# A change to a kernel

A Trainium2 kernel in raw Bass. Each change is traced through the code before it is run; then its result is given, and at the end why.

## The inputs

From the reference program:

~~~python
kernel_name = 'mk_dlrm_tower_d1_rec_r8_ea4f64'
~~~

The reference program's inputs, by name, type and shape:

~~~text
dense_ctx: float32 [1024, 16]
ids: int32 [1024, 32]
tbl_0: float32 [1000, 16]
tbl_1: float32 [12500, 16]
tbl_2: float32 [125000, 16]
tbl_3: float32 [12500, 16]
tbl_4: float32 [125000, 16]
tbl_5: float32 [1250, 16]
tbl_6: float32 [1000, 16]
tbl_7: float32 [1000, 16]
tbl_8: float32 [1250, 16]
tbl_9: float32 [125000, 16]
tbl_10: float32 [1000, 16]
tbl_11: float32 [12500, 16]
tbl_12: float32 [125000, 16]
tbl_13: float32 [125000, 16]
tbl_14: float32 [1000, 16]
tbl_15: float32 [1250, 16]
tbl_16: float32 [125000, 16]
tbl_17: float32 [12500, 16]
tbl_18: float32 [125000, 16]
tbl_19: float32 [12500, 16]
tbl_20: float32 [1000, 16]
tbl_21: float32 [12500, 16]
tbl_22: float32 [125000, 16]
tbl_23: float32 [125000, 16]
tbl_24: float32 [125000, 16]
tbl_25: float32 [1000, 16]
tbl_26: float32 [125000, 16]
tbl_27: float32 [1000, 16]
tbl_28: float32 [1250, 16]
tbl_29: float32 [1000, 16]
tbl_30: float32 [125000, 16]
tbl_31: float32 [12500, 16]
W_top1: float32 [208, 512]
b_top1: float32 [512]
W_top2: float32 [512, 256]
b_top2: float32 [256]
W_top3: float32 [256, 1]
L0_rec_W0: float32 [32, 32, 64]
L0_rec_W1: float32 [32, 64, 64]
L0_rec_W2: float32 [32, 64, 64]
~~~

## The kernel

This version passes the check below. Parts that the changes do not touch are left out, as marked.

~~~python
from contextlib import ExitStack
import concourse.bass as bass
from concourse import mybir
F32 = mybir.dt.float32
I32 = mybir.dt.int32
U32 = mybir.dt.uint32
ALU = mybir.AluOpType
RELU = mybir.ActivationFunctionType.Relu
SQUARE = mybir.ActivationFunctionType.Square
AX_X = mybir.AxisListType.X
B, M, D = 1024, 32, 16
K = 64
Q = 4
CHUNK = 512
PAIR = 2 * CHUNK
NP = B * D // PAIR
BP = PAIR // D
BC = CHUNK // D
GPP = BP // Q
T = M // Q
ST = 4
XT = 2
QB = 2
RING = 4
POOL_RING = 2
M_BUFS = 3
POOL_FROM = 3
POOL_TWICE = 29
COPIED = 3
FIRST_RUN = 16
BURST = 4
WARM_FROM = 10
WARM = 5
SUMS_ONLY = (0, 2)
F1, F2 = 512, 256
NCTX = 16
SLOTS = [(1, 0), (2, 0), (1, 1)]
for _p in range(2, NP):
    SLOTS += [(1, _p), (2, _p - 1)]
SLOTS += [(2, NP - 1)]
NS = len(SLOTS)
SLOT_OF = {s: i for i, s in enumerate(SLOTS)}
def pool_units(i):
    return 2 if i >= POOL_TWICE else 1 if i >= POOL_FROM else 0
def v0_units(i):
    return T // 2 - pool_units(i)
UNIT_BASE = [0]
for _i in range(NS):
    UNIT_BASE.append(UNIT_BASE[-1] + v0_units(_i) + 4)
def sums_of(p):
    return ST if p in SUMS_ONLY else QB
def sums_to(p):
    return sum(sums_of(_p) for _p in range(1, p))
def rows_to(p):
    return p + 1 - sum(_p <= p for _p in SUMS_ONLY)
def sums_at(i):
    return (2, 4) if i == POOL_FROM else (1, 4)
def order(i):
    if i == 0:
        return [(v, u) for u in range(4) for v in range(2)]
    return [(0, u) for u in range(v0_units(i))] + [(1, u) for u in range(4)]
POOL_SEQ = []
for _i in range(POOL_FROM, NS):
    POOL_SEQ += [("u", _i, _k) for _k in range(pool_units(_i))]
    if SLOTS[_i][0] == 1 and SLOTS[_i][1] + 1 < NP:
        POOL_SEQ.append(("x", SLOTS[_i][1] + 1))
POOL_AT = {s: i for i, s in enumerate(POOL_SEQ)}
def pool_last(i):
    return POOL_AT[("u", i, pool_units(i) - 1)]
def build(nc, ids, limits, tables, wa, wb, wd, sel, early, copies, w1, w2, wt1, bt1, wt2, bt2, wt3, dense, out):
    ctx = ExitStack()
    with ctx:
        def sb(name, shape, dt=F32):
            return ctx.enter_context(nc.sbuf_tensor(name, shape, dt))
        def pb(name, shape):
            return ctx.enter_context(nc.psum_tensor(name, shape, F32))
        def sem(name):
            return ctx.enter_context(nc.semaphore(name))
        x0_dram = nc.dram_tensor("x0_scratch", [NP, 2 * M, PAIR], F32).ap()
        ids_sb = sb("ids_sb", [128, NP * GPP], I32)
        lim_sb = sb("lim_sb", [128, 2])
        rows_sb = sb("rows_sb", [128, NP * GPP], U32)
        gath = [sb(f"gath{i}", [128, GPP, D]) for i in range(2)]
        x0c = [sb(f"x0c{i}", [2 * M, CHUNK]) for i in range(2)]
        x_rep = sb("x_rep", [128, PAIR])
        x_rot = sb("x_rot", [128, XT, PAIR])
        xsq = sb("xsq", [128, CHUNK])
        sums_sq = sb("sums_sq", [128, QB, PAIR])
        m_rep = sb("m_rep", [128, M_BUFS * T, PAIR])
        wa_sb = sb("wa_sb", [128, ST, K])
        wb_sb = sb("wb_sb", [128, ST, K])
        w0_sb = sb("w0_sb", [128, ST, K])
        wd_sb = sb("wd_sb", [128, K])
        wdiag_sb = sb("wdiag_sb", [128, K])
        sel_sb = sb("sel_sb", [128, QB, 128])
        w_sb = [None, sb("w1_sb", [128, 2, T, K]), sb("w2_sb", [128, 2, T, K])]
        b1_sb = sb("b1_sb", [128, F1 // 128])
        b2_sb = sb("b2_sb", [128, F2 // 128])
# ... lines 99 to 101 left out
        xb = [sb(f"xb{i}", [128, PAIR]) for i in range(2)]
        prod = sb("prod", [128, RING, 2, PAIR])
        prod_pool = sb("prod_pool", [128, POOL_RING, 2, PAIR])
        unread = sb("unread", [128, T // 2, K])
        early_sb = xb[0][:, 0:(XT + ST) * 128]
        sel0_sb = early_sb[:, 0:XT * 128].rearrange("p (t n) -> p t n", n=128)
        selt_sb = early_sb[:, XT * 128:(XT + ST) * 128].rearrange("p (t n) -> p t n", n=128)
        half_sb = xb[0][:, (XT + ST) * 128:(XT + ST) * 128 + XT * K].rearrange("p (t k) -> p t k", k=K)
        wdiag0_sb = xb[0][:, PAIR - K:PAIR]
        copies_sb = xb[1][:, 0:2 * 128].rearrange("p (v n) -> p v n", n=128)
        spare = (NP - 3) % M_BUFS * T
        z01 = m_rep[:, spare, :]
# ... lines 114 to 121 left out
        acc1 = pb("acc1", [128, CHUNK])
        trio = pb("trio", [128, 3 * CHUNK])
        thirds = [trio[:, CHUNK * n:CHUNK * n + CHUNK] for n in range(3)]
        def end_of(p):
            return 0 if p % 2 else 2
        def pair_sum(p):
            first = 1 if p == 1 or end_of(p) == 0 else 0
            return trio[:, CHUNK * first:CHUNK * first + PAIR]
        def acc_of(l, p):
            if l == 1 or (l, p) == (0, 1):
                return acc1[:, :]
            return thirds[0 if (l, p) == (0, 0) else end_of(p) if l == 0 else end_of(p + 1)]
# ... lines 134 to 145 left out
        diag_ready = sem("diag_ready")
        gathered = [sem(f"gathered{i}") for i in range(2)]
        first_gathered = sem("first_gathered")
        x0_stored = sem("x0_stored")
        x0c_in = [sem(f"x0c_in{i}") for i in range(2)]
        x_in = sem("x_in")
        m_in = [[sem(f"m_in{i}_{j}") for j in range(T // 2)] for i in range(M_BUFS)]
        sums_ready = sem("sums_ready")
        sq_ready = sem("sq_ready")
        first_sums = sem("first_sums")
        first_sq = sem("first_sq")
        diag_half = sem("diag_half")
        early_x = sem("early_x")
        xsq_ready = sem("xsq_ready")
        l0_done = sem("l0_done")
        rep0_ready = sem("rep0_ready")
        rep1_ready = sem("rep1_ready")
        xb_ready = sem("xb_ready")
# ... lines 164 to 166 left out
        pool_ready = sem("pool_ready")
        pool_used = sem("pool_used")
        state_ready = [sem(f"state_ready{l}") for l in range(3)]
# ... lines 170 to 175 left out
        out_done = sem("out_done")
        def after(eng, s, count):
            if count > 0:
                eng.wait_ge(s, count)
        def m_tiles(p, t, n):
            first = p % M_BUFS * T + t
            return m_rep[:, first:first + n, :]
        def m_loaded(eng, p, j):
            eng.wait_ge(m_in[p % M_BUFS][j], 16 * (p // M_BUFS + 1))
        def x_multiplied(eng, p):
            if p == 1:
                eng.wait_ge(early_x, 1)
            else:
                eng.wait_ge(pool_ready, POOL_AT[("x", p)] + 1)
        def gathered_all(eng, p):
            if p == 0:
                eng.wait_ge(first_gathered, 16 * WARM_FROM)
            eng.wait_ge(gathered[p % 2], 16 * (GPP * (p // 2 + 1) - (WARM_FROM if p % 2 == 0 else 0)))
        def store(eng, p, again):
            row = x0_dram[p, M * again:M * again + 1, :]
            dst = bass.AP(row.tensor, row.offset, [[PAIR // Q, Q], [PAIR, M], [1, PAIR // Q]])
            eng.dma_start(dst, gath[p % 2][:, :, :].rearrange("r g d -> r (g d)")).then_inc(x0_stored, 16)
        def x0c_loaded(eng, p):
            eng.wait_ge(x0c_in[p % 2], 64 + 32 * ((p - 1) // 2))
        def load_gathered(eng, p):
            rows = gath[p % 2][:, :, :].rearrange("r g d -> r (g d)")
            for q in range(Q):
                at = M * (q // 2), PAIR // Q * (q % 2)
                eng.dma_start(x0c[p % 2][at[0]:at[0] + M, at[1]:at[1] + PAIR // Q],
                              rows[M * q:M * q + M, :]).then_inc(x0c_in[p % 2], 16)
        def first_squares(second, half):
            tiles = sums_sq[:, :, :] if second else prod_pool[:, 0]
            return tiles[:, :, CHUNK * half:CHUNK * half + CHUNK].rearrange("p t (b c) -> p b t c", b=2)
        def by_block(sums):
            return sums[:, :].rearrange("p (b t c) -> p b t c", b=2, t=2)
        def slot_read(eng, i):
            eng.wait_ge(unit_ready, UNIT_BASE[i + 1])
            if i >= POOL_FROM:
                eng.wait_ge(pool_ready, pool_last(i) + 1)
        block = ctx.enter_context(nc.Block())
        @block.sync
        def _(sp):
            sp.dma_start(ids_sb[:, :], ids).then_inc(ids_in, 16)
            sp.dma_start(lim_sb[:, :], limits).then_inc(ids_in, 16)
            for p in range(NP):
                gathered_all(sp, p)
                if p in (1, 2):
                    load_gathered(sp, p)
                store(sp, p, 0)
                if p > 0:
                    store(sp, p, 1)
                sp.wait_ge(x0_stored, 32 * (p + 1))
                if p > 2:
                    sp.wait_ge(l0_done, p - 1)
                    for a in range(2):
                        sp.dma_start(x0c[p % 2][M * a:M * a + M, :],
                                     x0_dram[p, 0:M, CHUNK * a:CHUNK * a + CHUNK]).then_inc(x0c_in[p % 2], 16)
                if p not in SUMS_ONLY:
                    if p > 1:
                        x_multiplied(sp, p - 2 if p - 1 in SUMS_ONLY else p - 1)
                    row = x0_dram[p, 0:1, :]
                    src = bass.AP(row.tensor, row.offset, [[PAIR, M], [0, Q], [1, PAIR]])
                    sp.dma_start(x_rep[:, :], src).then_inc(x_in, 16)
                    for t in range(XT):
                        row = x0_dram[p, 1 + Q * t:2 + Q * t, :]
                        src = bass.AP(row.tensor, row.offset, [[PAIR, M], [PAIR, Q], [1, PAIR]])
                        sp.dma_start(x_rot[:, t, :], src).then_inc(x_in, 16)
                if p >= M_BUFS:
                    slot_read(sp, SLOT_OF[(2, p - M_BUFS)])
                for j in range(T // 2):
                    row = x0_dram[p, 2 * j:2 * j + 1, :]
                    src = bass.AP(row.tensor, row.offset, [[PAIR, M], [0, Q], [1, 2 * PAIR]])
                    sp.dma_start(m_tiles(p, 2 * j, 2), src).then_inc(m_in[p % M_BUFS][j], 16)
            slot_read(sp, SLOT_OF[(2, NP - 3)])
            for src, dst in ((wt1[0:2 * K, :], wt1a), (wt1[2 * K:3 * K + NCTX, :], wt1b), (wt2, wt2_sb), (wt3, wt3_sb[:, :, :]),
                             (bt1, b1_sb[:, :]), (bt2, b2_sb[:, :]), (dense, z2c[K:K + NCTX, :])):
                sp.dma_start(dst, src).then_inc(top_in, 16)
            for half in range(2):
                ps = slice(NP // 2 * half, NP // 2 * half + NP // 2)
                for l, dst in ((0, z01[0:K, :]), (1, z01[K:2 * K, :]), (2, z2c[0:K, :])):
                    sp.wait_ge(z_ready[l], ps.stop)
                    v = dst.rearrange("k (p a b) -> k p a b", a=2, b=BC)
                    for a in range(2):
                        sp.dma_start(v[:, ps, a, :], z_sb[l][K * a:K * a + K, ps, :]).then_inc(z_in[half], 16)
            sp.wait_ge(y_ready, 1)
            sp.dma_start(out.rearrange("(j c) one -> j (c one)", j=Q), y_sb[0:128:M, :]).then_inc(out_done, 16)
            sp.wait_ge(out_done, 16)
        @block.gpsimd
        def _(pool):
            def gather(first, count):
                for n in range(first, min(first + count, NP * GPP)):
                    p, g = n // GPP, n % GPP
                    if g == 0:
                        after(pool, x0_stored, 32 * (p - 1))
                        if p in (3, 4):
                            pool.wait_ge(x0c_in[p % 2], 16 * Q)
                    pool.indirect_dma_start(
                        out=gath[p % 2][:, g, :], out_offset=None, in_=tables,
                        in_offset=bass.IndirectOffsetOnAxis(ap=rows_sb[:, n:n + 1], axis=0),
                    ).then_inc(first_gathered if n < WARM_FROM else gathered[p % 2], 16)
            def product(at, in0, in1):
                if at < POOL_RING:
                    pool.wait_ge(l0_done, at + 2)
                else:
                    pool.wait_ge(pool_used, at - POOL_RING + 1)
                nc.gpsimd.tensor_tensor(prod_pool[:, at % POOL_RING], in0, in1[:, None, :].to_broadcast([128, 2, PAIR]),
                                        ALU.mult).then_inc(pool_ready, 1)
            def layer0_product(p):
                pool.wait_ge(x_in, 16 * (1 + XT) * rows_to(p))
                product(POOL_AT[("x", p)], x_rot[:, :, :], x_rep)
            def units(i):
                l, p = SLOTS[i]
                pool.wait_ge(xb_ready, i - POOL_FROM + 1)
                for k in range(pool_units(i)):
                    u = v0_units(i) + k
                    m_loaded(pool, p, u)
                    product(POOL_AT[("u", i, k)], m_tiles(p, 2 * u, 2), xb[i % 2])
            pool.wait_ge(rows_ready, 1)
            gather(0, FIRST_RUN)
            pool.wait_ge(first_sq, 1)
            gather(FIRST_RUN, BURST)
            pool.wait_ge(l0_done, 1)
            pool.wait_ge(w1_in, 16)
            ahead = 4 * GPP + BURST
            for k, n in enumerate(range(FIRST_RUN + BURST, ahead, BURST)):
                gather(n, BURST)
                after(pool, burst_out, k)
                nc.gpsimd.tensor_tensor(unread[:, :, :], w_sb[1][:, 0, 0:T // 2, :], w_sb[1][:, 1, 0:T // 2, :],
                                        ALU.mult).then_inc(burst_out, 1)
            for i in range(POOL_FROM, NS):
                l, p = SLOTS[i]
                if l == 1:
                    gather(ahead, 4)
                    units(i)
                    if p + 1 < NP:
                        layer0_product(p + 1)
                    gather(ahead + 4, 2)
                    ahead += 6
                else:
                    gather(ahead, 5)
                    units(i)
                    gather(ahead + 5, 5)
                    ahead += 10
        @block.vector
        def _(dve):
            dve.wait_ge(ids_in, 32)
            nc.vector.tensor_scalar(rows_sb[:, :], ids_sb[:, :], lim_sb[:, 0:1], lim_sb[:, 1:2],
                                    ALU.min, ALU.add).then_inc(rows_ready, 1)
            dve.wait_ge(w0_in, 5 * 16)
            nc.vector.tensor_tensor(w0_sb[:, 0:XT, :], wa_sb[:, 0:XT, :], wb_sb[:, 0:XT, :], ALU.add)
            nc.vector.tensor_tensor(wa_sb[:, XT:ST, :], wa_sb[:, XT:ST, :], wb_sb[:, XT:ST, :], ALU.add).then_inc(w0_summed, 1)
            dve.wait_ge(w0_summed, 1)
            nc.vector.tensor_scalar(half_sb, w0_sb[:, 0:XT, :], 0.5, None, ALU.mult)
            nc.vector.tensor_scalar(w0_sb[:, XT:ST, :], wa_sb[:, XT:ST, :], 0.5, None, ALU.mult).then_inc(w0_ready, 1)
            dve.wait_ge(diag_summed, 1)
            nc.vector.tensor_tensor(wdiag_sb[:, :], wd_sb[:, :], acc1[:, 0:K], ALU.subtract).then_inc(diag_taken, 1)
            dve.wait_ge(diag_taken, 1)
            nc.vector.tensor_tensor(wdiag0_sb, wdiag_sb[:, :], thirds[2][:, 0:K], ALU.subtract).then_inc(diag_ready, 1)
            def unit(number, in0, in1):
                after(dve, unit_used, number - RING + 1)
                nc.vector.tensor_tensor(prod[:, number % RING], in0, in1[:, None, :].to_broadcast([128, 2, PAIR]),
                                        ALU.mult).then_inc(unit_ready, 1)
            def unit_by_tile(number, in0, in1):
                dve.wait_ge(unit_used, number - RING + 1)
                for k in range(2):
                    nc.vector.tensor_tensor(prod[:, number % RING, k], in0[:, k], in1[:, :], ALU.mult).then_inc((tile_ready, unit_ready)[k], 1)
            def sum_d(l, p):
                dve.wait_ge(state_ready[l], p + 1)
                nc.vector.tensor_reduce(out=z_sb[l][:, p, :], in_=state[l][:, :].rearrange("k (b d) -> k b d", d=D),
                                        op=ALU.add, axis=AX_X).then_inc(z_ready[l], 1)
            for i, (l, p) in enumerate(SLOTS):
                base, nv = UNIT_BASE[i], v0_units(i)
                if i >= POOL_FROM:
                    dve.wait_ge(xb_ready, i - POOL_FROM + 1)
                else:
                    dve.wait_ge(rep0_ready, i + 1)
                for n, (v, u) in enumerate(order(i)):
                    if (v, u) == (1, 0):
                        dve.wait_ge(rep1_ready, i + 1)
                    m_loaded(dve, p, u)
                    (unit_by_tile if (i, n) == (0, 7) else unit)(base + n, m_tiles(p, 2 * u, 2), rep[v])
                    if (i, n) == (1, 4):
                        dve.wait_ge(x_in, 16 * (1 + XT))
                        nc.vector.tensor_tensor(prod_pool[:, 0], x_rot[:, :, :], x_rep[:, None, :].to_broadcast([128, XT, PAIR]),
                                                ALU.mult).then_inc(early_x, 1)
                    if (v, u) == (0, 1) and l == 1 and p < 3:
                        sum_d(0, p)
                    if (v, u) == ((1, 1) if p == 2 else (0, 1)) and l == 1 and p > 0:
                        sum_d(1, p - 1)
                    if (v, u) == (1, 0) and l == 2 and 0 < p < NP - 2:
                        sum_d(0, p + 2)
                    if (v, u) == ((0, 1) if i == NS - 2 else (1, 1)) and l == 2 and p > 0:
                        sum_d(2, p - 1)
                    if (v, u) == (0, 1) and i == NS - 1:
                        sum_d(1, NP - 1)
            sum_d(2, NP - 1)
        @block.scalar
        def _(act):
# ... lines 374 to 377 left out
            def relu_state(l, p):
                after(act, z_ready[l], p)
                if l < 2 and p > 0:
                    act.wait_ge(rep1_ready, SLOT_OF[(l + 1, p - 1)] + 1)
                nc.scalar.activation(state[l][:, :], acc_of(l, p), RELU).then_inc(state_ready[l], 1)
            def relu_slot(i):
                act.wait_ge(unit_used, UNIT_BASE[i + 1])
                if i >= POOL_FROM:
                    act.wait_ge(pool_used, pool_last(i) + 1)
                relu_state(*SLOTS[i])
            def relu0(p):
                act.wait_ge(l0_done, p + 1)
                relu_state(0, p)
            def square_x(p):
                x0c_loaded(act, p)
                act.wait_ge(l0_done, p)
                nc.scalar.activation(xsq[2 * M:4 * M, :], x0c[p % 2][:, :], SQUARE).then_inc(xsq_ready, 1)
            def square(p, n):
                act.wait_ge(sums_ready, sums_to(p) + n + 1)
                act.wait_ge(l0_done, p)
                t = n if p in SUMS_ONLY else XT + n
                dst = prod_pool[:, p - 1, t, :] if t < XT else sums_sq[:, t - XT, :]
                nc.scalar.activation(dst, pair_sum(p), SQUARE).then_inc(sq_ready, 1)
            def replicate(i, v, chunks=2):
                l, p = SLOTS[i]
                act.wait_ge(state_ready[l - 1], p + 1)
                for a in range(chunks):
                    for q in range(Q):
                        last = nc.scalar.copy(rep[v][M * q:M * q + M, CHUNK * a:CHUNK * a + CHUNK],
                                              state[l - 1][K * a + M * v:K * a + M * v + M, :])
                last.then_inc(rep1_ready if v else rep0_ready, 1)
            def copy_xb(i):
                if i < POOL_FROM:
                    return
                act.wait_ge(rep0_ready, i + 1)
                if i - 2 >= POOL_FROM:
                    act.wait_ge(pool_ready, pool_last(i - 2) + 1)
                nc.scalar.copy(xb[i % 2][:, :], rep[0][:, :]).then_inc(xb_ready, 1)
            act.wait_ge(ids_in, 32)
            nc.scalar.activation(state[2][:, 0:2], lim_sb[:, :], SQUARE)
            gathered_all(act, 0)
            store(act, 0, 1)
            nc.scalar.activation(xsq[:, 0:PAIR // Q], gath[0][:, :, :].rearrange("r g d -> r (g d)"), SQUARE).then_inc(xsq_ready, 1)
            act.wait_ge(first_sums, 1)
            for half, sums in enumerate((trio[:, 0:PAIR], rep[0])):
                nc.scalar.activation(first_squares(0, half), by_block(sums), SQUARE).then_inc(first_sq, 1)
            act.wait_ge(first_sums, 2)
            nc.scalar.activation(first_squares(1, 0), by_block(rep[1]), SQUARE).then_inc(first_sq, 1)
            for b, bank in enumerate((acc1, thirds[2])):
# ... lines 427 to 435 left out
            for i, (l, p) in enumerate(SLOTS):
# ... lines 437 to 450 left out
                elif i > 2 and nxt is not None:
                    square_x(nxt)
                    if i > 3:
                        relu_slot(i - 1)
                    square(nxt, 0)
                if i > 3 and l == 2 and p + 2 < NP:
                    relu0(p + 2)
                at_once = 3 < i < NS - 1 and SLOTS[i + 1] == (2, SLOTS[i - 1][1])
                if at_once:
                    relu_slot(i - 1)
                if i + 1 < NS:
                    act.wait_ge(unit_ready, UNIT_BASE[i] + v0_units(i))
                    if i + 1 > COPIED:
                        replicate(i + 1, 0)
                    copy_xb(i + 1)
                if i >= 3 and nxt is not None:
                    square(nxt, 1)
                if i > 3 and nxt is None and not at_once:
                    relu_slot(i - 1)
            relu_slot(NS - 1)
            act.wait_ge(top_in, 7 * 16)
            g = 0
            for half in range(2):
                for mt in range(F1 // 128):
                    act.wait_ge(top_ready, g + 1)
                    nc.scalar.activation(h1[:, mt, CHUNK * half:CHUNK * half + CHUNK], top[g % 4], RELU,
                                         bias=b1_sb[:, mt:mt + 1]).then_inc(top_read, 1)
# ... lines 478 to 487 left out
        def _(pe):
            def pair_sums(p, n):
                x0c_loaded(pe, p)
                if n == 0:
                    pe.wait_ge(state_ready[0], p)
                    if p == 2:
                        pe.wait_ge(state_ready[2], 1)
                else:
                    pe.wait_ge(sq_ready, sums_to(p) + n)
                t = n if p in SUMS_ONLY else XT + n
                sel_of = sel0_sb[:, t, :] if t < XT else sel_sb[:, t - XT, :]
                sums = pair_sum(p)
                if n < sums_of(p) - 1:
                    for a in range(2):
                        last = nc.tensor.matmul(sums[:, CHUNK * a:CHUNK * a + CHUNK], sel_of[M * a:M * a + M, :],
                                                x0c[p % 2][M * a:M * a + M, :], start=True, stop=True)
                    last.then_inc(sums_ready, 1)
                    return
                pe.wait_ge(xsq_ready, p + 1)
                if p == 1:
                    pe.wait_ge(state_ready[1], 1)
                elif p > 2:
                    pe.wait_ge(state_ready[2], p - 2)
                diag = wdiag0_sb if p in SUMS_ONLY else wdiag_sb
                acc = acc_of(0, p)
                for half in range(2):
                    for a in range(2):
                        last = nc.tensor.matmul(sums[K * half:K * half + K, CHUNK * a:CHUNK * a + CHUNK],
                                                sel_of[M * a:M * a + M, K * half:K * half + K],
                                                x0c[p % 2][M * a:M * a + M, :], start=True, stop=True)
                    a, rows = half, slice(M * (2 + half), M * (2 + half) + M)
                    nc.tensor.matmul(acc[K * a:K * a + K, :], diag[rows, :], xsq[rows, :], start=True, stop=False)
                last.then_inc(sums_ready, 1)
            def first_pair_sums():
                gathered_all(pe, 0)
                rows = gath[0][:, :, :].rearrange("r g d -> r (g d)")
                c = PAIR // Q
                pe.wait_ge(diag_ready, 1)
                for sel_of, banks in ((sel0_sb, (thirds[0], thirds[1], rep[0][:, 0:CHUNK], rep[0][:, CHUNK:PAIR])),
                                      (sel_sb, (rep[1][:, 0:CHUNK], rep[1][:, CHUNK:PAIR], acc1[:, :], thirds[2]))):
                    for t in range(2):
                        for q in range(Q):
                            last = nc.tensor.matmul(banks[q][:, c * t:c * t + c], sel_of[M * q:M * q + M, t, :],
                                                    rows[M * q:M * q + M, :], start=True, stop=True)
                    last.then_inc(first_sums, 1)
            def layer0_tile(acc, w, src, start, stop):
                for a in range(2):
                    last = nc.tensor.matmul(acc[K * a:K * a + K, :], w, src[:, CHUNK * a:CHUNK * a + CHUNK],
                                            start=start, stop=stop)
                return last
            def first_diagonal(b):
                c = PAIR // Q
                if b == 1:
                    pe.wait_ge(diag_half, 1)
                for a in range(2):
                    q = 2 * a + b
                    last = nc.tensor.matmul(thirds[0][K * a:K * a + K, c * b:c * b + c], wdiag0_sb[M * q:M * q + M, :],
                                            xsq[M * q:M * q + M, 0:c], start=False, stop=False)
                if b == 0:
                    last.then_inc(diag_half, 1)
            def first_layer0():
                pe.wait_ge(xsq_ready, 1)
                pe.wait_ge(first_sq, 2)
                layer0_tile(thirds[0], half_sb[:, 0, :], prod_pool[:, 0, 0, :], True, False)
                first_diagonal(0)
                layer0_tile(thirds[0], half_sb[:, 1, :], prod_pool[:, 0, 1, :], False, False)
                first_diagonal(1)
                pe.wait_ge(first_sq, 5)
                for t in range(QB):
                    last = layer0_tile(thirds[0], w0_sb[:, XT + t, :], sums_sq[:, t, :], False, t == QB - 1)
                last.then_inc(l0_done, 1)
            def layer0(p):
                acc = acc_of(0, p)
                pe.wait_ge(sq_ready, sums_to(p + 1))
                if p in SUMS_ONLY:
                    for t in range(XT):
                        layer0_tile(acc, half_sb[:, t, :], prod_pool[:, p - 1, t, :], False, False)
                layer0_tile(acc, w0_sb[:, XT, :], sums_sq[:, 0, :], False, False)
                if p not in SUMS_ONLY:
                    x_multiplied(pe, p)
                    at = 0 if p == 1 else POOL_AT[("x", p)] % POOL_RING
                    for t in range(XT):
                        last = layer0_tile(acc, w0_sb[:, t, :], prod_pool[:, at, t, :], False, False)
                    if p > 1:
                        last.then_inc(pool_used, 1)
                layer0_tile(acc, w0_sb[:, XT + 1, :], sums_sq[:, 1, :], False, True).then_inc(l0_done, 1)
            def copy_state(i, v):
                l, p = SLOTS[i][0] - 1, SLOTS[i][1]
                pe.wait_ge(state_ready[l], p + 1)
                if i == 1:
                    pe.wait_ge(unit_ready, UNIT_BASE[1])
                elif i > 1:
                    pe.wait_ge(unit_ready, UNIT_BASE[i - 1] + v0_units(i - 1))
                for a in range(2):
                    last = nc.tensor.matmul(rep[v][:, CHUNK * a:CHUNK * a + CHUNK], copies_sb[K * a:K * a + K, v, :],
                                            state[l][K * a:K * a + K, :], start=True, stop=True)
                last.then_inc(rep1_ready if v else rep0_ready, 1)
            def unit(acc, src, ws, start, stop, used, number=None):
                for k, w in enumerate(ws):
                    if k == 1 and number is not None:
                        pe.wait_ge(unit_ready, number + 1)
                    for a in range(2):
                        last = nc.tensor.matmul(acc[K * a:K * a + K, :], w, src[:, k, CHUNK * a:CHUNK * a + CHUNK],
                                                start=start and k == 0, stop=stop and k == 1)
                last.then_inc(used, 1)
            pe.wait_ge(w0_ready, 1)
            for acc, w, first in ((acc1, w0_sb[:, XT:ST, :], XT), (thirds[2], half_sb, 0)):
                for t in range(2):
                    last = nc.tensor.matmul(acc[:, 0:K], selt_sb[:, first + t, :], w[:, t, :], start=t == 0, stop=t == 1)
            last.then_inc(diag_summed, 1)
            pe.wait_ge(first_gathered, 16 * WARM_FROM)
            pe.wait_ge(diag_ready, 1)
            pe.wait_ge(w1_in, 16)
            for _ in range(WARM):
# ... lines 602 to 609 left out
            for i, (l, p) in enumerate(SLOTS):
                base, nv = UNIT_BASE[i], v0_units(i)
                acc, w = acc_of(l, p), w_sb[l]
                pooled = pool_units(i)
                after(pe, state_ready[l], p if l == 1 else p - 1)
                def pool_unit(k):
                    at, u = POOL_AT[("u", i, k)], nv + k
                    pe.wait_ge(pool_ready, at + 1)
                    unit(acc, prod_pool[:, at % POOL_RING], [w[:, 0, 2 * u + j, :] for j in range(2)],
                         False, k == pooled - 1, pool_used)
                for n, (v, u) in enumerate(order(i)):
# ... lines 621 to 626 left out
                         n == 0, not pooled and n == nv + 3, unit_used, base + n if by_tile else None)
                    if pooled == 2 and n == 2:
                        pool_unit(0)
                    if i >= 3 and l == 1 and p + 1 < NP and n in sums_at(i):
                        pair_sums(p + 1, sums_at(i).index(n))
                    if (i, n) == (0, 7):
                        copy_state(1, 0)
                        pair_sums(1, 0)
                    if (i, n) == (1, 0):
                        pair_sums(1, 1)
                    if i == 2 and n in (0, 1, 2, 4):
                        pair_sums(2, (0, 1, 2, 4).index(n))
                    if i in (1, 2) and n == 5:
                        layer0(i)
                    if i in (1, 2) and n == 6:
                        copy_state(i + 1, 0)
                if pooled:
# ... lines 644 to 673 left out
def kernel(**inputs):
# ... lines 675 to 679 left out
    sizes = np.array([t.shape[0] for t in tbls])
    firsts = np.concatenate([[0], np.cumsum(sizes)[:-1]])
    w0 = np.asarray(inputs["L0_rec_W0"])
    k = np.arange(1, M // 2 + 1).reshape(ST, 1, Q) + np.zeros((1, M, 1), int)
    m = np.arange(M).reshape(1, M, 1) + np.zeros((ST, 1, Q), int)
    pm, ph = m.ravel(), (m + k).ravel() % M
    twice = (k.ravel() < M // 2).astype(np.float32)[:, None]
    def by_pair(a):
        return a.reshape(ST, 128, K).transpose(1, 0, 2)
# ... lines 689 to 691 left out
    sel = np.tile(sel.reshape(M, ST, 128), (Q, 1, 1))
    copies = np.tile(np.eye(K, dtype=np.float32).reshape(K, 2, 1, M), (2, 1, Q, 1)).reshape(128, 2, 128)
    def by_tile(w):
        n, v, t = np.ix_(np.arange(128), np.arange(2), np.arange(T))
        return np.asarray(w).reshape(M, 2 * M, K)[(n // Q + t) % M, M * v + n % M]
    def by_column(v, n):
        return np.asarray(v).reshape(n, 128).T
    ids = np.asarray(inputs["ids"]).reshape(NP, Q, GPP, M).transpose(1, 3, 0, 2).reshape(128, -1)
    args = {
        "ids": ids,
        "limits": np.tile(np.stack([sizes - 1, firsts], 1).astype(np.float32), (Q, 1)),
# ... lines 703 to 705 left out
        "wd": np.tile(w0[np.arange(M), np.arange(M)], (Q, 1)),
# ... lines 707 to 719 left out
    for name, a in args.items():
        a = np.ascontiguousarray(a)
        arrays[f"in_{name}"] = a
        aps.append(nc.dram_tensor(f"in_{name}", a.shape, mybir.dt.from_np(a.dtype), kind="ExternalInput").ap())
    aps.append(nc.dram_tensor("out_y", (B, 1), F32, kind="ExternalOutput").ap())
# ... lines 725 to 728 left out
~~~

## The check

Each version is built for the chip and then run in the instruction-level simulator with its race detector on. The run must end, and the outputs must be finite and agree with the reference within bounds. A version can fail by a data race, a semaphore race, a deadlock, NaN or inf, wrong values, a read of memory that it has not written, or a refusal by the build. The simulator fills memory that was never written with NaN and refuses most reads of bytes that still belong to an earlier tile.

## Change 1, to the kernel above

~~~diff
--- before.py
+++ after.py
@@ -32,6 +32,7 @@
 WARM_FROM = 10
 WARM = 5
 SUMS_ONLY = (0, 2)
+ADDED_FROM = 3
 F1, F2 = 512, 256
 NCTX = 16
 SLOTS = [(1, 0), (2, 0), (1, 1)]
@@ -51,22 +52,14 @@
     return ST if p in SUMS_ONLY else QB
 def sums_to(p):
     return sum(sums_of(_p) for _p in range(1, p))
-def rows_to(p):
-    return p + 1 - sum(_p <= p for _p in SUMS_ONLY)
-def sums_at(i):
-    return (2, 4) if i == POOL_FROM else (1, 4)
 def order(i):
     if i == 0:
         return [(v, u) for u in range(4) for v in range(2)]
     return [(0, u) for u in range(v0_units(i))] + [(1, u) for u in range(4)]
-POOL_SEQ = []
-for _i in range(POOL_FROM, NS):
-    POOL_SEQ += [("u", _i, _k) for _k in range(pool_units(_i))]
-    if SLOTS[_i][0] == 1 and SLOTS[_i][1] + 1 < NP:
-        POOL_SEQ.append(("x", SLOTS[_i][1] + 1))
+POOL_SEQ = [(_i, _k) for _i in range(POOL_FROM, NS) for _k in range(pool_units(_i))]
 POOL_AT = {s: i for i, s in enumerate(POOL_SEQ)}
 def pool_last(i):
-    return POOL_AT[("u", i, pool_units(i) - 1)]
+    return POOL_AT[(i, pool_units(i) - 1)]
 def build(nc, ids, limits, tables, wa, wb, wd, sel, early, copies, w1, w2, wt1, bt1, wt2, bt2, wt3, dense, out):
     ctx = ExitStack()
     with ctx:
@@ -82,16 +75,16 @@
         rows_sb = sb("rows_sb", [128, NP * GPP], U32)
         gath = [sb(f"gath{i}", [128, GPP, D]) for i in range(2)]
         x0c = [sb(f"x0c{i}", [2 * M, CHUNK]) for i in range(2)]
-        x_rep = sb("x_rep", [128, PAIR])
-        x_rot = sb("x_rot", [128, XT, PAIR])
+        pairs = sb("pairs", [128, ST, PAIR])
         xsq = sb("xsq", [128, CHUNK])
-        sums_sq = sb("sums_sq", [128, QB, PAIR])
         m_rep = sb("m_rep", [128, M_BUFS * T, PAIR])
         wa_sb = sb("wa_sb", [128, ST, K])
         wb_sb = sb("wb_sb", [128, ST, K])
         w0_sb = sb("w0_sb", [128, ST, K])
         wd_sb = sb("wd_sb", [128, K])
         wdiag_sb = sb("wdiag_sb", [128, K])
+        wdiag0_sb = sb("wdiag0_sb", [128, K])
+        half_sb = sb("half_sb", [128, XT, K])
         sel_sb = sb("sel_sb", [128, QB, 128])
         w_sb = [None, sb("w1_sb", [128, 2, T, K]), sb("w2_sb", [128, 2, T, K])]
         b1_sb = sb("b1_sb", [128, F1 // 128])
@@ -103,11 +96,10 @@
         prod = sb("prod", [128, RING, 2, PAIR])
         prod_pool = sb("prod_pool", [128, POOL_RING, 2, PAIR])
         unread = sb("unread", [128, T // 2, K])
+        x_rot, sums_sq, x_rep = pairs[:, 0:XT, :], pairs[:, XT:ST, :], prod_pool[:, 1, 1, :]
         early_sb = xb[0][:, 0:(XT + ST) * 128]
         sel0_sb = early_sb[:, 0:XT * 128].rearrange("p (t n) -> p t n", n=128)
         selt_sb = early_sb[:, XT * 128:(XT + ST) * 128].rearrange("p (t n) -> p t n", n=128)
-        half_sb = xb[0][:, (XT + ST) * 128:(XT + ST) * 128 + XT * K].rearrange("p (t k) -> p t k", k=K)
-        wdiag0_sb = xb[0][:, PAIR - K:PAIR]
         copies_sb = xb[1][:, 0:2 * 128].rearrange("p (v n) -> p v n", n=128)
         spare = (NP - 3) % M_BUFS * T
         z01 = m_rep[:, spare, :]
@@ -125,7 +117,7 @@
         def end_of(p):
             return 0 if p % 2 else 2
         def pair_sum(p):
-            first = 1 if p == 1 or end_of(p) == 0 else 0
+            first = 1 if p == 1 else 0
             return trio[:, CHUNK * first:CHUNK * first + PAIR]
         def acc_of(l, p):
             if l == 1 or (l, p) == (0, 1):
@@ -149,6 +141,9 @@
         x0_stored = sem("x0_stored")
         x0c_in = [sem(f"x0c_in{i}") for i in range(2)]
         x_in = sem("x_in")
+        base_in = [sem(f"base_in{n}") for n in range(2)]
+        pairs_in = [sem(f"pairs_in{n}") for n in range(2)]
+        pairs_sq = sem("pairs_sq")
         m_in = [[sem(f"m_in{i}_{j}") for j in range(T // 2)] for i in range(M_BUFS)]
         sums_ready = sem("sums_ready")
         sq_ready = sem("sq_ready")
@@ -182,11 +177,6 @@
             return m_rep[:, first:first + n, :]
         def m_loaded(eng, p, j):
             eng.wait_ge(m_in[p % M_BUFS][j], 16 * (p // M_BUFS + 1))
-        def x_multiplied(eng, p):
-            if p == 1:
-                eng.wait_ge(early_x, 1)
-            else:
-                eng.wait_ge(pool_ready, POOL_AT[("x", p)] + 1)
         def gathered_all(eng, p):
             if p == 0:
                 eng.wait_ge(first_gathered, 16 * WARM_FROM)
@@ -204,14 +194,14 @@
                 eng.dma_start(x0c[p % 2][at[0]:at[0] + M, at[1]:at[1] + PAIR // Q],
                               rows[M * q:M * q + M, :]).then_inc(x0c_in[p % 2], 16)
         def first_squares(second, half):
-            tiles = sums_sq[:, :, :] if second else prod_pool[:, 0]
+            tiles = sums_sq if second else prod_pool[:, 0]
             return tiles[:, :, CHUNK * half:CHUNK * half + CHUNK].rearrange("p t (b c) -> p b t c", b=2)
         def by_block(sums):
             return sums[:, :].rearrange("p (b t c) -> p b t c", b=2, t=2)
         def slot_read(eng, i):
             eng.wait_ge(unit_ready, UNIT_BASE[i + 1])
             if i >= POOL_FROM:
-                eng.wait_ge(pool_ready, pool_last(i) + 1)
+                eng.wait_ge(pool_ready, 2 * (pool_last(i) + 1))
         block = ctx.enter_context(nc.Block())
         @block.sync
         def _(sp):
@@ -230,16 +220,18 @@
                     for a in range(2):
                         sp.dma_start(x0c[p % 2][M * a:M * a + M, :],
                                      x0_dram[p, 0:M, CHUNK * a:CHUNK * a + CHUNK]).then_inc(x0c_in[p % 2], 16)
-                if p not in SUMS_ONLY:
-                    if p > 1:
-                        x_multiplied(sp, p - 2 if p - 1 in SUMS_ONLY else p - 1)
-                    row = x0_dram[p, 0:1, :]
+                row = x0_dram[p, 0:1, :]
+                if p == 1:
                     src = bass.AP(row.tensor, row.offset, [[PAIR, M], [0, Q], [1, PAIR]])
-                    sp.dma_start(x_rep[:, :], src).then_inc(x_in, 16)
-                    for t in range(XT):
-                        row = x0_dram[p, 1 + Q * t:2 + Q * t, :]
-                        src = bass.AP(row.tensor, row.offset, [[PAIR, M], [PAIR, Q], [1, PAIR]])
-                        sp.dma_start(x_rot[:, t, :], src).then_inc(x_in, 16)
+                    sp.dma_start(x_rep, src).then_inc(x_in, 16)
+                    row = x0_dram[p, 1:2, :]
+                    src = bass.AP(row.tensor, row.offset, [[PAIR, M], [ST * PAIR, Q], [1, XT * PAIR]])
+                    sp.dma_start(x_rot, src).then_inc(x_in, 16)
+                elif p >= ADDED_FROM:
+                    sp.wait_ge(l0_done, p if p > ADDED_FROM else 2)
+                    src = bass.AP(row.tensor, row.offset, [[PAIR, M], [0, 2 * Q], [1, PAIR]])
+                    for n in range(2):
+                        sp.dma_start(pairs[:, 2 * n:2 * n + 2, :], src).then_inc(base_in[n], 16)
                 if p >= M_BUFS:
                     slot_read(sp, SLOT_OF[(2, p - M_BUFS)])
                 for j in range(T // 2):
@@ -273,23 +265,23 @@
                         out=gath[p % 2][:, g, :], out_offset=None, in_=tables,
                         in_offset=bass.IndirectOffsetOnAxis(ap=rows_sb[:, n:n + 1], axis=0),
                     ).then_inc(first_gathered if n < WARM_FROM else gathered[p % 2], 16)
-            def product(at, in0, in1):
-                if at < POOL_RING:
-                    pool.wait_ge(l0_done, at + 2)
-                else:
-                    pool.wait_ge(pool_used, at - POOL_RING + 1)
-                nc.gpsimd.tensor_tensor(prod_pool[:, at % POOL_RING], in0, in1[:, None, :].to_broadcast([128, 2, PAIR]),
+            def add_partners(p, n):
+                pool.wait_ge(base_in[n], 16 * (p - ADDED_FROM + 1))
+                row = x0_dram[p, 1 + 2 * n:2 + 2 * n, :]
+                src = bass.AP(row.tensor, row.offset, [[PAIR, M], [ST * PAIR, Q], [1, 2 * PAIR]])
+                pool.dma_start(pairs[:, 2 * n:2 * n + 2, :], src, accum_op=ALU.add).then_inc(pairs_in[n], 16)
+            def half_unit(i, k, j):
+                at, t = POOL_AT[(i, k)], 2 * (v0_units(i) + k) + j
+                if j == 0:
+                    if k == 0:
+                        pool.wait_ge(xb_ready, i - POOL_FROM + 1)
+                    m_loaded(pool, SLOTS[i][1], t // 2)
+                    if at < POOL_RING:
+                        pool.wait_ge(l0_done, ADDED_FROM)
+                    else:
+                        pool.wait_ge(pool_used, at - POOL_RING + 1)
+                nc.gpsimd.tensor_tensor(prod_pool[:, at % POOL_RING, j], m_tiles(SLOTS[i][1], t, 1)[:, 0], xb[i % 2][:, :],
                                         ALU.mult).then_inc(pool_ready, 1)
-            def layer0_product(p):
-                pool.wait_ge(x_in, 16 * (1 + XT) * rows_to(p))
-                product(POOL_AT[("x", p)], x_rot[:, :, :], x_rep)
-            def units(i):
-                l, p = SLOTS[i]
-                pool.wait_ge(xb_ready, i - POOL_FROM + 1)
-                for k in range(pool_units(i)):
-                    u = v0_units(i) + k
-                    m_loaded(pool, p, u)
-                    product(POOL_AT[("u", i, k)], m_tiles(p, 2 * u, 2), xb[i % 2])
             pool.wait_ge(rows_ready, 1)
             gather(0, FIRST_RUN)
             pool.wait_ge(first_sq, 1)
@@ -304,18 +296,17 @@
                                         ALU.mult).then_inc(burst_out, 1)
             for i in range(POOL_FROM, NS):
                 l, p = SLOTS[i]
-                if l == 1:
-                    gather(ahead, 4)
-                    units(i)
-                    if p + 1 < NP:
-                        layer0_product(p + 1)
-                    gather(ahead + 4, 2)
-                    ahead += 6
-                else:
-                    gather(ahead, 5)
-                    units(i)
-                    gather(ahead + 5, 5)
-                    ahead += 10
+                if l == 1 and p + 1 < NP:
+                    for n in range(2):
+                        add_partners(p + 1, n)
+                if i == POOL_FROM:
+                    gather(ahead, BURST)
+                    ahead += BURST
+                for k in range(pool_units(i)):
+                    for j in range(2):
+                        gather(ahead, BURST)
+                        ahead += BURST
+                        half_unit(i, k, j)
         @block.vector
         def _(dve):
             dve.wait_ge(ids_in, 32)
@@ -325,12 +316,12 @@
             nc.vector.tensor_tensor(w0_sb[:, 0:XT, :], wa_sb[:, 0:XT, :], wb_sb[:, 0:XT, :], ALU.add)
             nc.vector.tensor_tensor(wa_sb[:, XT:ST, :], wa_sb[:, XT:ST, :], wb_sb[:, XT:ST, :], ALU.add).then_inc(w0_summed, 1)
             dve.wait_ge(w0_summed, 1)
-            nc.vector.tensor_scalar(half_sb, w0_sb[:, 0:XT, :], 0.5, None, ALU.mult)
+            nc.vector.tensor_scalar(half_sb[:, :, :], w0_sb[:, 0:XT, :], 0.5, None, ALU.mult)
             nc.vector.tensor_scalar(w0_sb[:, XT:ST, :], wa_sb[:, XT:ST, :], 0.5, None, ALU.mult).then_inc(w0_ready, 1)
             dve.wait_ge(diag_summed, 1)
             nc.vector.tensor_tensor(wdiag_sb[:, :], wd_sb[:, :], acc1[:, 0:K], ALU.subtract).then_inc(diag_taken, 1)
             dve.wait_ge(diag_taken, 1)
-            nc.vector.tensor_tensor(wdiag0_sb, wdiag_sb[:, :], thirds[2][:, 0:K], ALU.subtract).then_inc(diag_ready, 1)
+            nc.vector.tensor_tensor(wdiag0_sb[:, :], wdiag_sb[:, :], thirds[2][:, 0:K], ALU.subtract).then_inc(diag_ready, 1)
             def unit(number, in0, in1):
                 after(dve, unit_used, number - RING + 1)
                 nc.vector.tensor_tensor(prod[:, number % RING], in0, in1[:, None, :].to_broadcast([128, 2, PAIR]),
@@ -355,8 +346,8 @@
                     m_loaded(dve, p, u)
                     (unit_by_tile if (i, n) == (0, 7) else unit)(base + n, m_tiles(p, 2 * u, 2), rep[v])
                     if (i, n) == (1, 4):
-                        dve.wait_ge(x_in, 16 * (1 + XT))
-                        nc.vector.tensor_tensor(prod_pool[:, 0], x_rot[:, :, :], x_rep[:, None, :].to_broadcast([128, XT, PAIR]),
+                        dve.wait_ge(x_in, 2 * 16)
+                        nc.vector.tensor_tensor(prod_pool[:, 0], x_rot, x_rep[:, None, :].to_broadcast([128, XT, PAIR]),
                                                 ALU.mult).then_inc(early_x, 1)
                     if (v, u) == (0, 1) and l == 1 and p < 3:
                         sum_d(0, p)
@@ -395,9 +386,11 @@
             def square(p, n):
                 act.wait_ge(sums_ready, sums_to(p) + n + 1)
                 act.wait_ge(l0_done, p)
-                t = n if p in SUMS_ONLY else XT + n
-                dst = prod_pool[:, p - 1, t, :] if t < XT else sums_sq[:, t - XT, :]
+                dst = sums_sq[:, n, :] if p == 1 else prod_pool[:, 1 - n // XT, n % XT, :]
                 nc.scalar.activation(dst, pair_sum(p), SQUARE).then_inc(sq_ready, 1)
+            def square_pairs(p, n):
+                act.wait_ge(pairs_in[n], 16 * (p - ADDED_FROM + 1))
+                nc.scalar.activation(pairs[:, 2 * n:2 * n + 2, :], pairs[:, 2 * n:2 * n + 2, :], SQUARE).then_inc(pairs_sq, 1)
             def replicate(i, v, chunks=2):
                 l, p = SLOTS[i]
                 act.wait_ge(state_ready[l - 1], p + 1)
@@ -411,7 +404,7 @@
                     return
                 act.wait_ge(rep0_ready, i + 1)
                 if i - 2 >= POOL_FROM:
-                    act.wait_ge(pool_ready, pool_last(i - 2) + 1)
+                    act.wait_ge(pool_ready, 2 * (pool_last(i - 2) + 1))
                 nc.scalar.copy(xb[i % 2][:, :], rep[0][:, :]).then_inc(xb_ready, 1)
             act.wait_ge(ids_in, 32)
             nc.scalar.activation(state[2][:, 0:2], lim_sb[:, :], SQUARE)
@@ -452,7 +445,6 @@
                     square_x(nxt)
                     if i > 3:
                         relu_slot(i - 1)
-                    square(nxt, 0)
                 if i > 3 and l == 2 and p + 2 < NP:
                     relu0(p + 2)
                 at_once = 3 < i < NS - 1 and SLOTS[i + 1] == (2, SLOTS[i - 1][1])
@@ -464,7 +456,8 @@
                         replicate(i + 1, 0)
                     copy_xb(i + 1)
                 if i >= 3 and nxt is not None:
-                    square(nxt, 1)
+                    square_pairs(nxt, 0)
+                    square_pairs(nxt, 1)
                 if i > 3 and nxt is None and not at_once:
                     relu_slot(i - 1)
             relu_slot(NS - 1)
@@ -506,8 +499,6 @@
                 pe.wait_ge(xsq_ready, p + 1)
                 if p == 1:
                     pe.wait_ge(state_ready[1], 1)
-                elif p > 2:
-                    pe.wait_ge(state_ready[2], p - 2)
                 diag = wdiag0_sb if p in SUMS_ONLY else wdiag_sb
                 acc = acc_of(0, p)
                 for half in range(2):
@@ -556,21 +547,33 @@
                 for t in range(QB):
                     last = layer0_tile(thirds[0], w0_sb[:, XT + t, :], sums_sq[:, t, :], False, t == QB - 1)
                 last.then_inc(l0_done, 1)
-            def layer0(p):
+            def early_layer0(p):
                 acc = acc_of(0, p)
                 pe.wait_ge(sq_ready, sums_to(p + 1))
                 if p in SUMS_ONLY:
-                    for t in range(XT):
-                        layer0_tile(acc, half_sb[:, t, :], prod_pool[:, p - 1, t, :], False, False)
+                    for t in range(ST):
+                        w = half_sb[:, t, :] if t < XT else w0_sb[:, t, :]
+                        last = layer0_tile(acc, w, prod_pool[:, 1 - t // XT, t % XT, :], False, t == ST - 1)
+                    last.then_inc(l0_done, 1)
+                    return
                 layer0_tile(acc, w0_sb[:, XT, :], sums_sq[:, 0, :], False, False)
-                if p not in SUMS_ONLY:
-                    x_multiplied(pe, p)
-                    at = 0 if p == 1 else POOL_AT[("x", p)] % POOL_RING
-                    for t in range(XT):
-                        last = layer0_tile(acc, w0_sb[:, t, :], prod_pool[:, at, t, :], False, False)
-                    if p > 1:
-                        last.then_inc(pool_used, 1)
+                pe.wait_ge(early_x, 1)
+                for t in range(XT):
+                    layer0_tile(acc, w0_sb[:, t, :], prod_pool[:, 0, t, :], False, False)
                 layer0_tile(acc, w0_sb[:, XT + 1, :], sums_sq[:, 1, :], False, True).then_inc(l0_done, 1)
+            def layer0(p):
+                acc = acc_of(0, p)
+                pe.wait_ge(xsq_ready, p + 1)
+                pe.wait_ge(state_ready[2], p - 2)
+                for a in range(2):
+                    rows = slice(M * (2 + a), M * (2 + a) + M)
+                    nc.tensor.matmul(acc[K * a:K * a + K, :], wdiag0_sb[rows, :], xsq[rows, :], start=True, stop=False)
+                for n in range(2):
+                    pe.wait_ge(pairs_sq, 2 * (p - ADDED_FROM) + n + 1)
+                    for t in range(2 * n, 2 * n + 2):
+                        w = half_sb[:, t, :] if t < XT else w0_sb[:, t, :]
+                        last = layer0_tile(acc, w, pairs[:, t, :], False, t == ST - 1)
+                last.then_inc(l0_done, 1)
             def copy_state(i, v):
                 l, p = SLOTS[i][0] - 1, SLOTS[i][1]
                 pe.wait_ge(state_ready[l], p + 1)
@@ -591,7 +594,7 @@
                                                 start=start and k == 0, stop=stop and k == 1)
                 last.then_inc(used, 1)
             pe.wait_ge(w0_ready, 1)
-            for acc, w, first in ((acc1, w0_sb[:, XT:ST, :], XT), (thirds[2], half_sb, 0)):
+            for acc, w, first in ((acc1, w0_sb[:, XT:ST, :], XT), (thirds[2], half_sb[:, :, :], 0)):
                 for t in range(2):
                     last = nc.tensor.matmul(acc[:, 0:K], selt_sb[:, first + t, :], w[:, t, :], start=t == 0, stop=t == 1)
             last.then_inc(diag_summed, 1)
@@ -613,8 +616,8 @@
                 pooled = pool_units(i)
                 after(pe, state_ready[l], p if l == 1 else p - 1)
                 def pool_unit(k):
-                    at, u = POOL_AT[("u", i, k)], nv + k
-                    pe.wait_ge(pool_ready, at + 1)
+                    at, u = POOL_AT[(i, k)], nv + k
+                    pe.wait_ge(pool_ready, 2 * (at + 1))
                     unit(acc, prod_pool[:, at % POOL_RING], [w[:, 0, 2 * u + j, :] for j in range(2)],
                          False, k == pooled - 1, pool_used)
                 for n, (v, u) in enumerate(order(i)):
@@ -627,8 +630,6 @@
                          n == 0, not pooled and n == nv + 3, unit_used, base + n if by_tile else None)
                     if pooled == 2 and n == 2:
                         pool_unit(0)
-                    if i >= 3 and l == 1 and p + 1 < NP and n in sums_at(i):
-                        pair_sums(p + 1, sums_at(i).index(n))
                     if (i, n) == (0, 7):
                         copy_state(1, 0)
                         pair_sums(1, 0)
@@ -637,7 +638,7 @@
                     if i == 2 and n in (0, 1, 2, 4):
                         pair_sums(2, (0, 1, 2, 4).index(n))
                     if i in (1, 2) and n == 5:
-                        layer0(i)
+                        early_layer0(i)
                     if i in (1, 2) and n == 6:
                         copy_state(i + 1, 0)
                 if pooled:
@@ -680,7 +681,7 @@
     sizes = np.array([t.shape[0] for t in tbls])
     firsts = np.concatenate([[0], np.cumsum(sizes)[:-1]])
     w0 = np.asarray(inputs["L0_rec_W0"])
-    k = np.arange(1, M // 2 + 1).reshape(ST, 1, Q) + np.zeros((1, M, 1), int)
+    k = np.arange(1, M // 2 + 1).reshape(Q, ST).T.reshape(ST, 1, Q) + np.zeros((1, M, 1), int)
     m = np.arange(M).reshape(1, M, 1) + np.zeros((ST, 1, Q), int)
     pm, ph = m.ravel(), (m + k).ravel() % M
     twice = (k.ravel() < M // 2).astype(np.float32)[:, None]
~~~

### Trace

1. The hunks, in order.
- Constants: `ADDED_FROM = 3`. `rows_to` and `sums_at` go, and `POOL_SEQ` now holds only (slot, unit).
- Buffers: `pairs` [128,4,1024] is added, with `x_rot` and `sums_sq` as its halves. `x_rep` becomes `prod_pool[:, 1, 1]`. `half_sb` and `wdiag0_sb` get their own memory.
- `pair_sum` is simplified. Semaphores `base_in`, `pairs_in` and `pairs_sq` are added, and `x_multiplied` goes.
- `slot_read` counts pool halves.
- sync: p=1 loads `x_rep` and `x_rot` with two DMAs; p>=3 writes a broadcast base into `pairs`.
- gpsimd: accumulating DMAs, `half_unit`, and a new gather schedule.
- vector: own-buffer operands, and `x_in` waited at 32.
- scalar: new `square` destinations, and `square_pairs` in place.
- tensor: `early_layer0`, a new `layer0`, and no pair sums for p>=3.
- Host: the order of `k`.

2. Are the constants consistent? PAIR=1024, NP=16, GPP=16, T=8, and (1,p) is slot 2p-1 for p>=2 while (2,p) is slot 2p+2 for p<=14. The new `k` gives k[t,q] = 1+4q+t. The source of `x_rot` starts at row 1 with `[[PAIR, M], [ST * PAIR, Q], [1, XT * PAIR]]`, so partition 4m+q, tile t gets row m+1+4q+t. `add_partners` starts at row 1+2n and fills tiles 2n and 2n+1, which matches. The largest row is 3+31+12+1 = 47, below 64. The base pattern `[[PAIR, M], [0, 2 * Q], [1, PAIR]]` enumerates m, then (q,tile), then 1024 elements, which is the destination order with row m. Each destination element is named once.

3. Is the arithmetic right? For p>=3 all four tiles hold (a+b)^2, weighted by `half_sb` for tiles 0,1 and by the already halved `w0_sb` for tiles 2,3. The diagonal must then lose every half weight: `wdiag0_sb` subtracts both `acc1` and `thirds[2]` sums. p=2 uses the same weights with four squares. p=1 keeps two products and two squares with `wdiag_sb`. The values agree; lines 689 to 691, which build `sel`, are left out, but the printed `pm` and `ph` follow the new `k`.

4. Can early users of the aliases collide? `x_rep` lands in `prod_pool[:, 1, 1]` at p=1, and p=0 uses only `prod_pool[:, 0]`. The DVE multiply reads it after `x_in` 32, the full count of two DMAs. `square(2, 1)` overwrites it after `l0_done` 2, and `early_layer0(1)` waited on `early_x`. `square(2, 2)` and `(2, 3)` overwrite `prod_pool[:, 0]`, whose reader is that same layer 0. `sums_sq` for p=1 is written after `l0_done` 1. All are closed by those waits. The DVE write of `prod_pool[:, 0]` follows `rep0_ready` 2, which depends on `state_ready[0]` 1 and so on `l0_done` 1.

5. Base writes into `pairs`. At p=3 sync waits `l0_done` 2: readers of `x_rot` (DVE) and `sums_sq` (PE) finished before that count, and p=2 uses no part of `pairs`. At p=8 it waits `l0_done` 8, meaning layer0(7) has read `pairs`. At p=15 it waits 15. The x0 store wait `32 * (p + 1)` comes before the base DMA, and gpsimd's DRAM read follows through `base_in`.

6. Is the accumulate ordered after the base? The Trainium skill's DMA page says an accumulate reads its destination and writes later, so an overlapping write is lost, and one queue gives no order. `pool.wait_ge(base_in[n], 16 * (p - ADDED_FROM + 1))` gives 16 at p=3 and 208 at p=15. Each semaphore has one DMA in flight, because the next base needs `l0_done`, which needs the squares. ScalarE waits `pairs_in[n]` at the same counts. Accumulation is issued from gpsimd, as that page requires, with fp32 on both sides. Closed.

7. `pairs_sq`: p=3 gives 1 then 2, p=4 gives 3 then 4, p=15 gives 25 and 26. PE waits `2 * (p - ADDED_FROM) + n + 1`, identical. `square_pairs` reads and writes the same addresses in one instruction, with no shift between them.

8. PSUM for the new `layer0(p)`. It opens with start=True in `thirds[end_of(p)]`, one matmul for each half of the partitions, hence separate quadrants. The previous occupant is acc(2,p-3), slot 2p-4; its reader increments `state_ready[2]` to p-2, which is the value waited. For p=3 the bank last held `pair_sum(2)`, whose reads preceded PE's `sq_ready` 6 wait in `early_layer0(2)`; for p>=4, acc(0,p-2) was read before slot 2p-5's copies were made. The sum `pair_sum(2)` itself still starts at bank 0, as `end_of(2)` is 2.

9. `xsq` and `x0c`. The removed pair sums took PE's `x0c` reads away; ScalarE's `x0c_loaded` remains, with 64+32=96 at p=3, equal to four loads plus two. `square_x(p)` waits `l0_done` p, after the reader of the old `xsq`. The x0c reload waits `l0_done` p-1, after the `xsq_ready` that layer0(p-2) consumed.

10. Pool ring. Units at=0 and 1 wait `l0_done` 3, so `early_layer0(2)` has read all four half slots. Unit at=2 waits `pool_used` 1, and PE now increments it only per unit. Both halves write under the j=0 wait. `pool_ready` rises by 2 per unit; `slot_read`, `copy_xb` and `pool_unit` all use 2*(index+1). `m_loaded` for t//2 covers both halves, since t starts even. The relu wait `pool_last(i) + 1` stays on `pool_used`, correctly unscaled.

11. Could gpsimd block on its own gathers? At slot 3 it starts with 68 gathers issued, and p=3 needs 64. Slot 3 adds 12, giving 80; each one-unit slot then adds 8. At slot 2p-1 the count is 16p+40, and `add_partners(p+1)` needs 16p+32. For p=3 that is 88 against 80; for p=14, 264 capped at 256. The base for p+1 also needs layer0(p), issued around slot 2p-3, and the m load's `slot_read` of slot 2p-4; both are earlier. Gather n=96 at slot 6 waits `x0_stored` 160; store(4) needs only 80 gathers and precedes its base wait. No cycle appears.

12. Does the PE/ScalarE pair cycle? `square_pairs` sits where `square(nxt, 1)` was, after `relu_slot(i - 1)` for i>3, so `state_ready[2]` p-2 comes first: p=4 needs 2, from relu_slot(4) at i=5. The call site of `layer0` is partly left out (lines 644 to 673); the relu0 position puts layer0(p+1) at the end of slot (1,p), and its inputs need nothing later from PE.

13. `half_sb` and `wdiag0_sb` live past slot 3, where `copy_xb(4)` overwrites `xb[0]`. Own buffers, written by DVE before `w0_ready` and `diag_ready`, close this. `sel0_sb` has its last use at p=2. Space shrinks: 20 KiB of separate buffers become 16 KiB plus 768 bytes. `half_unit` has plain SBUF operands, legal on GpSimd. Top buffers' definitions are partly left out; those loads start after slot 28, while `pairs` is last read in slot 27.

14. The forecast is a pass. The riskiest new access is the accumulate into `pairs` over the base DMA; `base_in[n]` before it, `pairs_in[n]` after it and `l0_done` before the next base close it. What remains is the unseen call site and the builder's handling of the accumulating copy.

Verdict before the run: it passes the check (chance of passing: 85 in 100).

### Result

The version passed the check.

## Why change 1 passed

A near version deadlocked:

~~~text
DeadlockException: Deadlock detected!
simulate(): machine quiescent with 41 timeline(s) still parked — deadlock:
  Core 0: DVE is stuck at I-1404 (TensorTensor, kernel.py:350): x_in (Sem118) is 32 and must be >= 48. Everything found on this core that adds to it has run; SP I-71 (DMACo
~~~

From that version to this one:

~~~diff
--- before.py
+++ after.py
@@ -347,5 +347,5 @@
                     (unit_by_tile if (i, n) == (0, 7) else unit)(base + n, m_tiles(p, 2 * u, 2), rep[v])
                     if (i, n) == (1, 4):
-                        dve.wait_ge(x_in, 16 * (1 + XT))
+                        dve.wait_ge(x_in, 2 * 16)
                         nc.vector.tensor_tensor(prod_pool[:, 0], x_rot, x_rep[:, None, :].to_broadcast([128, XT, PAIR]),
                                                 ALU.mult).then_inc(early_x, 1)
~~~

The most fragile change at p=1 is the number of loads on `x_in`. The old code issued one `x_rep` load and `XT` = 2 separate `x_rot` loads, so its wait of `16 * (1 + XT)` = 48 matched.

The new code issues one DMA into `x_rep` and one two-tile DMA into `x_rot`. The printed code has no other increment of `x_in`, because p>=3 uses `base_in` and `pairs_in`. The total is therefore 2 * 16 = 32 for the whole run. `dve.wait_ge(x_in, 2 * 16)` asks for exactly that, and so also for both loads complete before the multiply reads them.

The near version kept 48. Its message says `x_in` "is 32 and must be >= 48" and that everything found that adds to it has run. DVE stops at the multiply, `early_x` never rises, and the later layers starve.

The rule comes from the code and the message: a wait may ask for no more than its increments add up to. The Trainium skill's DMA page adds that a DMA's full count is 16 and only the full count means the data landed. The accumulate into `pairs` is the other main risk. It is held by `base_in[n]` before it, `pairs_in[n]` after it and `l0_done` before the next base.

The trace in hindsight. The forecast was right. Step 4 decided it: "after `x_in` 32, the full count of two DMAs". Steps 6 and 7 recount correctly: 16 and 208 for `base_in`, 25 and 26 for `pairs_sq`.

Step 2 is false in one place: "(2,p) is slot 2p+2 for p<=14". That holds for p from 1 to 14; `(2, 0)` is slot 1. Step 8's "slot 2p-4" inherits this at p=3, where the slot is 1; the awaited `state_ready[2]` value of 1 is still right. Step 11's "`slot_read` of slot 2p-4" has the same slip at p=3, where sync reads slot 1; that slot is earlier still, so its conclusion stands.

Step 12 rested on left-out lines for the call of `layer0`, and step 3 partly for `sel`. The pass settles that the build accepts the accumulating copy and, in the simulator, that the call site works; how either runs on a chip is not settled, since it was not run there.

To carry over. When a change merges several DMAs that share a semaphore, recount the increments that remain and compare every wait on it, on every engine. Here two loads give 32, and a wait left at 48 hangs.
